# A change to a kernel

A Trainium2 kernel in raw Bass. Each change is traced through the code before it is run; then its result is given, and at the end why.

## The inputs

The reference program's inputs, by name, type and shape:

~~~text
x: float32 [8, 256, 1024]
itok_B_2_6: int32 [8]
itok_B_1_7: int32 [8]
L0_cond_W_gate: float32 [2752, 1024]
L0_cond_W_up: float32 [2752, 1024]
L0_cond_W_down: float32 [1024, 2752]
L0_cond_A_gate: float32 [1, 16, 16, 1024]
L0_cond_B_gate: float32 [1, 16, 2752, 16]
L0_cond_A_up: float32 [1, 16, 16, 1024]
L0_cond_B_up: float32 [1, 16, 2752, 16]
L0_cond_A_down: float32 [1, 16, 16, 2752]
L0_cond_B_down: float32 [1, 16, 1024, 16]
L1_cond_weight: float32 [1024, 1024]
L1_cond_bias: float32 [1024]
L1_cond_lora_a_weights: float32 [8, 16, 1024]
L1_cond_lora_b_weights: float32 [8, 1024, 16]
L1_cond_scaling_factors: float32 [8]
~~~

## The kernel

This version passes the check below. Parts that the changes do not touch are left out, as marked.

~~~python
from contextlib import ExitStack
import concourse.bass as bass
from concourse import mybir
F32 = mybir.dt.float32
F32R = mybir.dt.float32r
ACT = mybir.ActivationFunctionType
ALU = mybir.AluOpType
P = 128
Q = 32
NQ = P // Q
KT = 8
KP = KT // 2
TT = 512
T = 1024
HALVES = 2
RAW = 3
RING = 4
USES = {"P1": ["A11"], "P2": ["A12"], "P3": ["S4"], "P4": ["A22"], "P5": ["S1"], "P6": ["S2"], "P7": ["S3"],
        "N": ["N"], "C": ["S"], "D": [], "A0": [], "A1": [], "E11": [], "E21": [], "E12": [], "E22": [],
        "c1": ["A11"], "c": ["A12"], "d1": ["A21"], "d": ["A22"]}
# ... lines 21 to 23 left out
def build(nc, x, l0_index, l1_index, w_gate, w_up, w_down, a_gate, b_gate, a_up, b_up, a_down, b_down,
          w_out, bias_in, a_out, b_out, scale_in, out):
    NB, NS, H = x.shape
    F = w_gate.shape[0]
    R = a_gate.shape[2]
    HQ = H // NQ
    FB = 256
    FULL = F // P
    UNITS = FULL + 1
    ALL = HALVES * UNITS
    HC = P // 2
    BLOCKS = 11
    assert (NS, H, 2 * R, F, NB) == (256, KT * P, Q, FULL * P + HC, 8)
# ... lines 37 to 40 left out
    with ExitStack() as ctx:
        def sem(name):
            return ctx.enter_context(nc.semaphore(name))
        base = -(-nc.sbuf_base // 64) * 64
        ctx.enter_context(nc.sbuf_tensor("arena", [P, 212832 // 4], F32))
        def at(name, offset, shape, dtype=F32):
            return nc.alloc_sbuf_tensor_at(name, shape, dtype, offset=base + offset)
        XR = {r: at(f"X_{r}", 16384 * i, [P, 2, KP, TT], F32R) for i, r in enumerate(REGIONS)}
# ... lines 49 to 51 left out
        xs = [at("xs0", 204800, [P, 2, TT]), at("xs1", 147456, [P, 2, TT])]
# ... lines 53 to 55 left out
        raw_first = {"G": at("raw_gate", 190464, [P, 1024]), "U": at("raw_up", 194560, [P, 1024])}
        x_first = {n: at(f"x_first{n}", o, [P, 2048]) for n, o in ((2, 65536), (4, 65536 + 8192), (6, 32768))}
        s_sum = [at(f"s{j + 1}", 172032 + 2048 * j, [P, KP, P]) for j in range(4)]
        p1buf, qbuf, vbuf, c21buf, s1buf = (at(n, 180224 + 2048 * j, [P, TT]) for j, n in enumerate(
            ("p1buf", "qbuf", "vbuf", "c21buf", "s1buf")))
# ... lines 61 to 68 stand in the diff
        acts = [at(f"act{j}", o, [P, 2, HALVES * T], F32R) for j, o in enumerate(ACT_HOMES)]
        act_last = at("act_last", ACT_HOMES[0], [P, HALVES * T], F32R)
        Wd = [at(f"Wd{j}", o, [P, 2, 2, KT, P], F32R) for j, o in enumerate((98304, 172032))]
        turned = [at("turned0", 155648, [P, 1024]), at("turned1", 151552, [P, 1024])]
# ... lines 73 to 80 left out
        X1hi = [[at(f"X1hi{pr}{g}", o, [P, 4, T], F32R) for g, o in enumerate(homes)]
                for pr, homes in enumerate(((81920, 172032), (65536, 98304)))]
# ... lines 83 to 89 left out
        Bo = [at(f"Bo{j}", 198656 + 2048 * j, [96, 4, P], F32R) for j in range(2)]
        bo_turned = at("bo_turned", 202752, [Q, 512])
        zeros = at("zeros", 208896, [96, 2, HC])
        indices = at("indices", 209408, [1, 2 * NB], mybir.dt.int32)
# ... lines 94 to 99 stand in the diff
            return ps[2 * z + i // 2][:, (i % 2) * TT:(i % 2 + 1) * TT]
        def x_slot(kq, name):
            part = xt[kq][:, :, :].rearrange("p (j e) t -> p j e t", e=2)
            row, col = int(name[1]) - 1, int(name[2]) - 1
            return part[:, :, row, col * TT:(col + 1) * TT]
# ... lines 105 to 149 left out
        def stages_of(u):
# ... lines 151 to 156 left out
            if u == FULL:
                return ["P1", "N", "P2", "C"]
# ... lines 159 to 164 left out
        for U in range(ALL):
# ... lines 166 to 168 left out
        ITEMS = [(U, item, s) for U, s in STAGES for item in USES[s]]
        w_at = {(U, item): n for n, (U, item, _) in enumerate(ITEMS)}
        w_hi, w_lo = sem("w_hi"), sem("w_lo")
        first_full = {"G": sem("first_gate"), "U": sem("first_up")}
# ... lines 173 to 176 left out
        ag_turned, b_turned, bf_hi, bf_lo = (sem(n) for n in ("ag_turned", "b_turned", "bf_hi", "bf_lo"))
# ... lines 178 to 181 left out
        act_stored = [sem(f"act_stored{c}") for c in range(2)]
        t_copied, t_summed, t_masked, t_hi, t_lo = (sem(n) for n in (
            "t_copied", "t_summed", "t_masked", "t_hi", "t_lo"))
# ... lines 185 to 190 stand in the diff
            for U in range(ALL):
                h, u = divmod(U, UNITS)
                if u == 0:
                    if h == 1:
                        order += [("x", 1, 6), ("x", 1, 7)]
                    order += [("Ag", h, 1), ("G", U + 1), ("b", h, 0), ("U", U + 1)]
                    continue
                if u < FULL:
                    order.append(("G", U + 1))
# ... lines 200 to 207 left out
                if h == 0 and u == FULL - 1:
                    order += [("G", U + 2), ("x", 1, 4), ("x", 1, 5)]
# ... lines 210 to 226 left out
        def dmas(item):
# ... lines 228 to 233 left out
            return 8 if item[0] == "G" and half_tile(item[1]) else 4
# ... lines 235 to 237 left out
        for n, item in enumerate(RAW_ORDER):
# ... lines 239 to 256 left out
        def wait_w_low(eng, U, item):
            eng.wait_ge(w_lo, w_at[U, item] + 1)
# ... lines 259 to 304 left out
        C_PAIRS = [2, 0] + [(3, 2, 1, 0)[m % 4] for m in range(2 * KT - 2)]
# ... lines 306 to 313 left out
        def wait_turned(eng, item):
            kind = item[0]
            if kind == "G":
# ... lines 317 to 329 left out
        def w_places(U, item):
            slot = ring[w_at[U, item] % RING]
            if item[0] == "A":
                buf = TG if item[1] == "1" else TU
                src = buf[:, :, :].rearrange("p (j e) m -> p e j m", e=2)[:, int(item[2]) - 1]
            else:
                src = s_sum[{"S": 0, "N": 1}[item] if len(item) == 1 else int(item[1]) - 1][:, :, :]
            return src, slot[:, 0, :, :], slot[:, 1, :, :]
        def item_places(item, g):
            src = turned[t_at[item] % 2]
            ks = slice(4 * g, 4 * g + 4)
            if item[0] == "D":
                _, bb, e = item
                c, cols = (g, e) if bb < BLOCKS - 1 else (e, g)
                homes = [Wd[bb % 2][:, c, l, :, cols * 64:(cols + 1) * 64].rearrange("p k (q i) -> p q k i", q=2)
                         for l in range(2)]
                return src[:, g * 512:(g + 1) * 512].rearrange("p (q k i) -> p q k i", q=2, k=KT), homes[0], homes[1]
            if item[0] == "Al":
                return (src[:, :].rearrange("p (k w r) -> p k w r", k=KT, w=4)[:, ks],
# ... lines 349 to 357 stand in the diff
            elif u == FULL - 1:
# ... lines 359 to 365 stand in the diff
                eng.dma_start(raw_first[kind][c * Q:(c + 1) * Q, :].rearrange("i (q m) -> i q m", q=NQ),
                              rows[:, 0:2 * NQ:2, c * HQ:(c + 1) * HQ]).then_inc(first_full[kind], 16)
        def ag_rows(eng, buf, filled, w, rows_of):
            for b, row in enumerate(rows_of):
                rows = (a_gate[0], a_up[0])[w][bass.ds(row, 1), :, :].rearrange("o r m -> (o r) m")
                for q in range(NQ):
                    eng.dma_start(buf[q * Q + b * R:q * Q + (b + 1) * R, w * HQ:(w + 1) * HQ],
                                  rows[:, q * HQ:(q + 1) * HQ]).then_inc(filled, 16)
        def store_out(eng, m, c, qs=range(NQ)):
            k, pr = divmod(m, 2)
            eng.wait_ge(out_turned, (k // 2 * 2 + pr) * 2 + c + 1)
            for q in qs:
                col = q * HQ + (k - 1) * Q
                rows = out_tokens[pr * T + c * TT:pr * T + (c + 1) * TT, col:col + 2 * Q]
                eng.dma_start(rows.rearrange("(t i) m -> i t m", i=Q), ct[c][q * Q:(q + 1) * Q, :, :]
# ... lines 381 to 383 left out
        def _(eng):
# ... lines 385 to 392 left out
            def turn_tile(item):
                kind, U = item
                if U == 0:
                    eng.wait_ge(first_full[kind], NQ * 16)
# ... lines 397 to 399 left out
                if kind == "G":
                    if U > 0:
                        wait_w_low(eng, U - 1, "A12")
# ... lines 403 to 413 left out
                V.transpose(dst[:, :, :].rearrange("p k (q i) -> p k q i", q=NQ),
                            src[:, :].rearrange("p (q k i) -> p k q i", q=NQ, k=KT)).then_inc(done, 1)
# ... lines 416 to 422 left out
                    name = {1: "S", 2: "N"}[i] if half_tile(V_) else f"S{i}"
                    wait_w_low(eng, V_, name)
            def sums(U, which):
# ... lines 426 to 428 left out
                for i in which:
# ... lines 430 to 436 left out
                    elif i == 2:
# ... lines 438 to 440 left out
                        V.tensor_tensor(s2, s1, a11, ALU.subtract).then_inc(s_ready[1], 1)
# ... lines 442 to 446 left out
            def sums_half_tile(U):
# ... lines 448 to 454 left out
                V.tensor_scalar(s_sum[1][:, :, :], a11, -1.0, None, ALU.mult).then_inc(s_ready[1], 1)
            def turn_x(item):
                kind, h, n = item
                if kind == "x" and h == 0 and n >= 2:
                    first = n // 2 * 2
                    eng.wait_ge(x_first_full[first], NQ * 16)
# ... lines 461 to 475 left out
            def x_sum(h, name, kq):
# ... lines 477 to 498 left out
                V.tensor_tensor(out_, in0, in1, ALU.subtract).then_inc(x_sums.up((h, name, kq)), 1)
            def x_low(h, name, kq):
                eng.wait_ge(x_hi.sem, x_hi.after((h, name, kq)))
                V.tensor_tensor(x_home(name, kq, 1), x_source(name, kq), x_home(name, kq, 0).bitcast(F32),
                                ALU.subtract).then_inc(x_lo_d.up((h, name, kq)), 1)
            def turn_ag(item):
                _, h, p = item
# ... lines 506 to 508 left out
                elif h == 1:
                    eng.wait_ge(bf_lo, UNITS)
                V.transpose(ts[:, :].rearrange("p (k w i) -> p w k i", k=KT, w=2),
                            src[:, 0:512].rearrange("p (w k i) -> p w k i", k=KT, w=2)).then_inc(ag_turned, 1)
            def turn_b(item):
                _, h, b = item
                src = take(item)
                each = 8 if b < BLOCKS - 1 else 6
                eng.wait_ge(bf_lo, h * UNITS + 2 * b)
                if b == 0:
                    eng.wait_ge(ag_lo, 2 * h + 2)
                for p in range(2):
                    last = V.transpose(
                        ts[0:2 * Q, p * FB:p * FB + Q * each].rearrange("p (i j) -> p j i", j=each),
# ... lines 523 to 552 stand in the diff
                wait_stage(eng, U, "P6")
                V.tensor_tensor(qbuf[:, :], p1buf[:, :], bank(U % 2, "b"), ALU.add).then_inc(q_done, 1)
            def add_v(U):
                wait_stage(eng, U, "P7")
                eng.wait_ge(act_stored[1], 16 * U)
                V.tensor_tensor(vbuf[:, :], p1buf[:, :], bank(U % 2, "b"), ALU.add).then_inc(v_done, 1)
                eng.wait_ge(v_done, seven_half(U))
                V.tensor_tensor(vbuf[:, :], vbuf[:, :], bank(U % 2, "c"), ALU.add).then_inc(c22_done, 1)
            def add_v_third(U):
# ... lines 562 to 564 left out
                V.tensor_tensor(vbuf[:, :], qbuf[:, :], bank(U % 2, "c"), ALU.add).then_inc(v_done, 1)
            def add_c22_third(U):
                wait_stage(eng, U, "P7")
                eng.wait_ge(v_done, seven_half(U))
                V.tensor_tensor(vbuf[:, :], vbuf[:, :], bank(U % 2, "b"), ALU.add).then_inc(c22_done, 1)
            def add_c22(U):
                wait_stage(eng, U, "D")
                eng.wait_ge(c22_done, seven(U))
                V.tensor_tensor(vbuf[:, :], vbuf[:, :], bank(U % 2, "d"), ALU.add).then_inc(c22d_done, 1)
            def first_act(U):
# ... lines 575 to 577 left out
                V.tensor_tensor(c21buf[:, :], before[:, :], bank(U % 2, "b"), ALU.add).then_inc(c21_done, 1)
                eng.wait_ge(c21_done, seven(U))
                eng.wait_ge(silu1_done, U + 1)
                V.tensor_tensor(c21buf[:, :], c21buf[:, :], s1buf[:, :], ALU.mult).then_inc(act1_done, 1)
            def add_c12(U):
                wait_stage(eng, U, "P3")
                eng.wait_ge(q_done, seven_half(U))
                V.tensor_tensor(qbuf[:, :], qbuf[:, :], bank(U % 2, "c"), ALU.add).then_inc(c12_done, 1)
            def second_act(U):
                rows = slice(0, HC if half_tile(U) else P)
# ... lines 588 to 592 left out
                V.tensor_tensor(vbuf[rows, :], vbuf[rows, :], qbuf[rows, :], ALU.mult).then_inc(act2_done, 1)
            def plain_act1(U):
# ... lines 595 to 597 left out
                if U % UNITS == 0:
                    eng.wait_ge(t_lo, U // UNITS * 4 + 4)
                V.tensor_tensor(c21buf[:, :], s1buf[:, :], bank(U % 2, "b"), ALU.mult).then_inc(act1_done, 1)
            def plain_act2(U):
# ... lines 602 to 604 left out
                V.tensor_tensor(vbuf[:, :], qbuf[:, :], bank(U % 2, "d"), ALU.mult).then_inc(act2_done, 1)
            def half_tile_first(U):
                c11 = bank(U % 2, "a")
                eng.wait_ge(silu1_done, U + 1)
                eng.wait_ge(act_stored[0], 16 * U)
                V.tensor_tensor(c21buf[0:HC, :], s1buf[0:HC, :], c11[HC:P, :], ALU.mult).then_inc(act1_done, 1)
            def half_tile_second(U):
                c = bank(U % 2, "c")
# ... lines 613 to 615 left out
                V.tensor_tensor(qbuf[0:HC, :], p1buf[0:HC, :], c[0:HC, :], ALU.add).then_inc(q_done, 1)
                eng.wait_ge(act_stored[1], 16 * U)
                V.tensor_tensor(vbuf[0:HC, :], p1buf[HC:P, :], c[HC:P, :], ALU.add).then_inc(v_done, 1)
            def first_unit(U):
# ... lines 620 to 631 left out
                turn_tile(("G", U + 1))
                x_sum(h, "T1", 0)
                x_sum(h, "T2", 0)
                turn_b(("b", h, 0))
# ... lines 636 to 649 stand in the diff
            def second_unit(U):
                h = U // UNITS
                turn_tile(("G", U + 1))
                turn_tile(("U", U + 1))
# ... lines 654 to 659 left out
                turn_b(("b", h, 1))
                plain_act1(U)
                x_sum(h, "T4", 0)
# ... lines 663 to 669 stand in the diff
                add_q(U)
                x_low(h, "T3", 1)
                sums(U, (3,))
# ... lines 673 to 675 left out
                turn_tile(("G", U + 1))
                turn_tile(("U", U + 1))
                sums(U + 1, (1, 2))
# ... lines 679 to 685 stand in the diff
                h, u = divmod(U, UNITS)
                if not plain(U - 1):
                    second_act(U - 1)
                add_q(U)
                turn_tile(("G", U + 1))
                if u + 1 < FULL:
                    turn_tile(("U", U + 1))
# ... lines 693 to 698 left out
                if u in SPILL_UNITS:
                    turn_x(("y", h, SPILL_UNITS.index(u)))
                add_v(U)
# ... lines 702 to 708 stand in the diff
                        turn_x(("x", 1, 2 * (u - 18) + j))
                if h == 0 and u == FULL - 1:
                    turn_tile(("G", U + 2))
# ... lines 712 to 721 left out
                    turn_tile(("U", U + 1))
# ... lines 723 to 732 left out
            def turn_item(item):
# ... lines 734 to 739 left out
                elif n == 1:
                    wait_w_low(eng, ALL - 1, "A12")
# ... lines 742 to 762 left out
                else:
                    V.transpose(dst[:, :].rearrange("p (k q i) -> p k q i", k=KT, q=NQ),
                                src[:, :].rearrange("p (q k i) -> p k q i", q=NQ, k=KT)).then_inc(it_turned, 1)
            def bd_low(p):
                eng.wait_ge(it_hi.sem, it_hi.after((("Bd", p), 0)))
                V.tensor_tensor(Bd[p][2 * Q:3 * Q, :, :].rearrange("p k (q i) -> p q k i", q=NQ),
                                turned[t_at["Bd", p] % 2][0:Q, :].rearrange("p (q k i) -> p q k i", q=NQ, k=KT),
                                Bd[p][0:Q, :, :].rearrange("p k (q i) -> p q k i", q=NQ).bitcast(F32),
                                ALU.subtract).then_inc(bd_lo, 1)
            def turn_ad(bb):
# ... lines 773 to 775 left out
                for w in range(4):
                    for q in range(NQ):
                        groups = (slice(q, q + 5 - q // 2 * 2, 4 - q // 2 * 2) if bb == BLOCKS - 1 else
                                  slice(2 * q, 2 * q + 2))
                        last = V.transpose(
                            Ad_turned[q * Q:(q + 1) * Q, :, w, :],
                            Ad_raw[w * Q:(w + 1) * Q, :].rearrange("p (z i) -> p z i", i=Q)[:, groups, :])
                last.then_inc(ad_turned, 1)
            def add_down(s):
# ... lines 785 to 787 left out
                if k == "t" and bb == BLOCKS - 1:
                    eng.wait_ge(td_before, pr + 1)
                    for p in range(2):
                        one, part = tw_down[:, pr * T:][:, p * TT:(p + 1) * TT], src[:, p * TT:(p + 1) * TT]
# ... lines 792 to 795 left out
                elif k == "t":
                    cols = slice(pr * T, (pr + 1) * T)
# ... lines 798 to 812 left out
            def td_mask(pr):
                eng.wait_ge(td_summed, 3 * pr + 2)
                eng.wait_ge(b_added.sem, b_added.after((BLOCKS - 1, "t", pr)))
                for p in range(2):
                    one = tw_down[:, pr * T:][:, p * TT:(p + 1) * TT].rearrange("p (b t) -> p b t", b=2)
                    V.tensor_tensor(one, one, pick_half[:, 0:2].unsqueeze(2).to_broadcast([Q, 2, NS]), ALU.mult
                                    ).then_inc(td_masked, 1)
            def last_low(pr):
                cols = slice(pr * T, (pr + 1) * T)
# ... lines 822 to 824 left out
            def td_first(pr):
                cols = slice(pr * T, (pr + 1) * T)
                eng.wait_ge(td_copied, pr + 1)
                V.tensor_tensor(tw_down[:, cols], tw_down[:, cols], tacc[0:Q, cols], ALU.add).then_inc(td_before, 1)
            def td_low(pr, p):
                cols = slice(pr * T + p * TT, pr * T + (p + 1) * TT)
# ... lines 831 to 856 left out
            def last_block():
                for s in B_CLOSE[-18:]:
                    _, k, pr = s
# ... lines 860 to 890 left out
            def to_sum(pr):
                cols = slice(pr * T, (pr + 1) * T)
# ... lines 893 to 896 left out
                one = tw_out[:, :].rearrange("p (b t) -> p b t", b=4)
                V.tensor_tensor(one, one, pick_scale[:, 4 * pr:4 * pr + 4].unsqueeze(2).to_broadcast([Q, 4, NS]),
                                ALU.mult).then_inc(to_masked, 1)
            def to_low(pr):
                cols = slice(pr * T, (pr + 1) * T)
# ... lines 902 to 924 left out
            def add_out(m):
                k, pr = divmod(m, 2)
                one = co[pr][:, k % 2, :]
# ... lines 928 to 934 left out
            def last_out(m):
                k, pr = divmod(m, 2)
                eng.wait_ge(co_before, m + 1)
                for c in range(2):
                    one = co[pr][:, k % 2, c * TT:(c + 1) * TT]
# ... lines 940 to 971 left out
            turn_tile(("G", 0))
            turn_x(("x", 0, 1))
            turn_tile(("U", 0))
# ... lines 975 to 998 left out
        def _(sp):
            l0, l1 = {}, {}
            def batch_indices(table, batches):
                found, rows = ((l0, a_gate.shape[1]), (l1, a_out.shape[0]))[table]
# ... lines 1003 to 1010 left out
            def load_rows(item, w, group, step):
                buf, filled = slot(item)
                rows = w.rearrange("(g i) m -> i g m", i=Q)
# ... lines 1014 to 1017 left out
            def load_half_tile(item):
                buf, filled = slot(item)
                first = FULL * P // Q
                for w, weights in enumerate((w_gate, w_up)):
                    rows = weights.rearrange("(g i) m -> i g m", i=Q)
# ... lines 1023 to 1034 left out
            def load_x(item):
                _, h, n = item
# ... lines 1037 to 1048 left out
            def load_ag(item):
                _, h, p = item
# ... lines 1051 to 1053 left out
            def load_b(item):
                _, h, b = item
# ... lines 1056 to 1062 left out
            def load_down(item):
                _, bb, e = item
                buf, filled = slot(item)
                rows = w_down.rearrange("(g i) f -> i g f", i=Q)
# ... lines 1067 to 1083 left out
            def load_al(item):
                buf, filled = slot(item)
                for b in range(NB):
                    rows = a_out[bass.ds(l1[b], 1), :, :].rearrange("o r m -> (o r) m")
# ... lines 1088 to 1108 left out
            def load_act(t):
# ... lines 1110 to 1116 left out
                rows = P if t < FULL else HC
# ... lines 1118 to 1179 left out
        def _(eng):
            A = nc.scalar
# ... lines 1182 to 1189 left out
            made = [0]
            def w_high(U, item):
# ... lines 1192 to 1194 left out
                if n >= RING:
                    earlier, _, stage_ = ITEMS[n - RING]
# ... lines 1197 to 1205 left out
                src, hi, _ = w_places(U, item)
                A.activation(hi, src, ACT.Copy).then_inc(w_hi, 1)
# ... lines 1208 to 1217 left out
            def x_high(h, name, kq):
# ... lines 1219 to 1230 left out
                A.activation(x_home(name, kq, 0), x_source(name, kq), ACT.Copy).then_inc(x_hi.up((h, name, kq)), 1)
            def copy_p1(U):
                wait_stage(eng, U, "P1")
                if U % UNITS == PLAIN:
                    eng.wait_ge(t_lo, U // UNITS * 4 + 4)
                else:
                    eng.wait_ge(c21_done, seven(U - 1))
                A.activation(p1buf[:, :], bank(U % 2, "a"), ACT.Copy).then_inc(p1_done, 1)
            def silu_first(U):
                rows = slice(0, HC if half_tile(U) else P)
                wait_stage(eng, *c11_stage(U))
                eng.wait_ge(act1_done, U)
                A.activation(s1buf[rows, :], bank(U % 2, "a")[rows, :], ACT.Silu).then_inc(silu1_done, 1)
            def silu_second(U):
                rows = slice(0, HC if half_tile(U) else P)
# ... lines 1246 to 1249 left out
                A.activation(qbuf[rows, :], qbuf[rows, :], ACT.Silu).then_inc(silu2_done, 1)
            def silu_plain(U):
                wait_stage(eng, U, "E12")
                eng.wait_ge(act2_done, U)
                if U % UNITS == 0:
                    eng.wait_ge(t_lo, U // UNITS * 4 + 4)
                A.activation(qbuf[:, :], bank(U % 2, "c"), ACT.Silu).then_inc(silu2_done, 1)
            def store_act(U):
                h, u = divmod(U, UNITS)
                rows = slice(0, HC if half_tile(U) else P)
                for c, (done, buf) in enumerate(((act1_done, c21buf), (act2_done, vbuf))):
                    eng.wait_ge(done, U + 1)
                    eng.dma_start(act_d[u, rows, h * T + c * TT:h * T + (c + 1) * TT], buf[rows, :]
# ... lines 1263 to 1266 left out
                              xt[0][:, :, :]).then_inc(spilled, 16)
            def b_high(U):
                u = U % UNITS
# ... lines 1270 to 1281 stand in the diff
                wait_stage(eng, h * UNITS, f"A{p}")
                if h == 1:
# ... lines 1284 to 1290 stand in the diff
                for w in range(2):
# ... lines 1292 to 1299 stand in the diff
                    x_high(h, "B22", 0)
                    silu_second(U - 1)
                x_high(h, "B11", 1)
# ... lines 1303 to 1309 left out
                w_high(U + 1, "A11")
                w_high(U + 1, "A12")
# ... lines 1312 to 1322 left out
            def second_unit(U):
# ... lines 1324 to 1327 left out
                w_high(U + 1, "A11")
                silu_first(U)
                store_act(U - 1)
                w_high(U + 1, "S2")
                silu_plain(U)
                b_high(U + 1)
                w_high(U + 1, "S1")
                x_high(h, "T3", 0)
                x_high(h, "T3", 1)
                w_high(U + 1, "A12")
            def third_unit(U):
# ... lines 1339 to 1344 left out
                w_high(U, "S3")
# ... lines 1346 to 1406 left out
            def act_high(t, pr):
                cols = slice(pr * T, (pr + 1) * T)
# ... lines 1409 to 1420 left out
            def last_high(pr):
                cols = slice(pr * T, (pr + 1) * T)
# ... lines 1423 to 1425 left out
            def item_high(item):
# ... lines 1427 to 1447 left out
                for g in range(2):
                    src, hi, _ = item_places(item, g)
                    A.activation(hi, src, ACT.Copy).then_inc(it_hi.up((item, g)), 1)
            def bd_high(p):
# ... lines 1452 to 1460 left out
                for r in range(2):
                    last = A.activation(Bd[p][r * Q:(r + 1) * Q, :, :].rearrange("p k (q i) -> p q k i", q=NQ),
                                        src, ACT.Copy)
                last.then_inc(it_hi.up((("Bd", p), 0)), 1)
            def ad_high(bb):
# ... lines 1466 to 1470 left out
                A.activation(Ad[bb % 2][:, :, :, 0, :], Ad_turned[:, :, :, :], ACT.Copy).then_inc(ad_hi, 1)
            def td_copy(pr):
                cols = slice(pr * T, (pr + 1) * T)
                eng.wait_ge(b_added.sem, b_added.after((BLOCKS - 2, "t", pr)))
                eng.wait_ge(act_lo.sem, act_lo.after((ACT_TILES - 1, 1)))
                A.activation(tw_down[:, cols], tacc[Q:2 * Q, cols], ACT.Copy).then_inc(td_copied, 1)
            def td_high(pr):
                for p in range(2):
                    cols = slice(pr * T + p * TT, pr * T + (p + 1) * TT)
                    eng.wait_ge(td_masked, 2 * pr + p + 1)
                    eng.wait_ge(last_lo, pr + 1)
                    A.activation(Td[0:Q, cols], tw_down[:, cols], ACT.Copy)
                    A.activation(Td[2 * Q:3 * Q, cols], tw_down[:, cols], ACT.Copy).then_inc(td_hi, 1)
            def x1_high(pr, k):
# ... lines 1485 to 1489 left out
                A.activation(X1hi[pr][k // 4][:, k % 4, :], acc[pr][:, k, :], ACT.Copy).then_inc(x1_hi, 1)
            def bo_high(k):
# ... lines 1492 to 1496 left out
                for r in range(2):
                    last = A.activation(Bo[k % 2][r * Q:(r + 1) * Q, :, :],
                                        bo_turned[:, :].rearrange("p (w m) -> p w m", w=4), ACT.Copy)
                last.then_inc(bo_hi, 1)
            def to_copy(pr):
# ... lines 1502 to 1504 left out
                A.activation(tw_out[:, :], ps[A_PAIRS[pr]][Q:2 * Q, :], ACT.Copy).then_inc(to_copied, 1)
            def to_high(pr):
                cols = slice(pr * T, (pr + 1) * T)
                eng.wait_ge(to_masked, pr + 1)
                A.activation(To[0:Q, cols], tw_out[:, :], ACT.Copy)
                A.activation(To[2 * Q:3 * Q, cols], tw_out[:, :], ACT.Copy).then_inc(to_hi, 1)
            w_high(0, "A11")
            w_high(0, "A12")
            x_high(0, "B11", 0)
            x_high(0, "B21", 0)
            w_high(0, "A21")
            w_high(0, "A22")
            ag_rows(eng, raw[n % RAW], raw_full[n % RAW], 1, first_rows)
# ... lines 1518 to 1523 stand in the diff
                    first_unit(U)
                elif u < PLAIN:
                    second_unit(U)
# ... lines 1527 to 1586 left out
            for c in range(2):
                eng.wait_ge(out_stored[c], KT * NQ * 16)
        @block.gpsimd
        def _(eng):
            G = nc.gpsimd
            for q in range(NQ):
                eng.dma_start(bias[q * Q:(q + 1) * Q, :],
                              bias_in.rearrange("(q k i) -> q i k", q=NQ, k=KT)[q],
# ... lines 1595 to 1604 left out
            G.tensor_scalar(pick_half[:, :], pick[:, :], 0.5, None, ALU.mult).then_inc(pick_ready, 1)
            made = [0]
            def w_low(U, item):
                n = w_at[U, item]
                assert n == made[0]
                made[0] += 1
                eng.wait_ge(w_hi, n + 1)
                src, hi, low = w_places(U, item)
                G.tensor_tensor(low, src, hi.bitcast(F32), ALU.subtract).then_inc(w_lo, 1)
            def x_low(h, name, kq):
                eng.wait_ge(x_hi.sem, x_hi.after((h, name, kq)))
                G.tensor_tensor(x_home(name, kq, 1), x_source(name, kq), x_home(name, kq, 0).bitcast(F32),
                                ALU.subtract).then_inc(x_lo_p.up((h, name, kq)), 1)
            def ag_low(h, p):
                eng.wait_ge(ag_hi, 2 * h + p + 1)
                G.tensor_tensor(AG[p][:, :, :, 1, :], ts[:, :].rearrange("p (k w r) -> p k w r", k=KT, w=2),
                                AG[p][:, :, :, 0, :].bitcast(F32), ALU.subtract).then_inc(ag_lo, 1)
            def first_unit(U):
                h = U // UNITS
                if h == 0:
                    for item in ("A11", "A12", "A21", "A22"):
                        w_low(U, item)
                else:
                    w_low(U, "A21")
                    w_low(U, "A22")
                x_low(h, "B22", 0)
                ag_low(h, 0)
                x_low(h, "B21", 1)
                x_low(h, "B22", 1)
# ... lines 1634 to 1647 stand in the diff
                G.tensor_tensor(acts[t % 3][:, 1, cols], stage[t % 2][:, cols],
                                acts[t % 3][:, 0, cols].bitcast(F32), ALU.subtract
                                ).then_inc(act_lo.up((t, pr)), 1)
            def item_low(item):
                for g in range(2):
                    eng.wait_ge(it_hi.sem, it_hi.after((item, g)))
                    src, hi, low = item_places(item, g)
                    last = G.tensor_tensor(low, src, hi.bitcast(F32), ALU.subtract)
                last.then_inc(it_lo.up(item), 1)
            def ad_low(bb):
                eng.wait_ge(ad_hi, bb + 1)
                G.tensor_tensor(Ad[bb % 2][:, :, :, 1, :], Ad_turned[:, :, :, :],
                                Ad[bb % 2][:, :, :, 0, :].bitcast(F32), ALU.subtract).then_inc(ad_lo, 1)
            def x1_low(pr, k):
                eng.wait_ge(x1_hi, pr * KT + k + 1)
                G.tensor_tensor(X1lo[pr][:, k, :], acc[pr][:, k, :],
                                X1hi[pr][k // 4][:, k % 4, :].bitcast(F32), ALU.subtract).then_inc(x1_lo_p, 1)
            for U in range(ALL):
# ... lines 1666 to 1669 left out
                    second_unit(U)
                elif u == PLAIN:
                    third_unit(U)
# ... lines 1673 to 1684 stand in the diff
                    w_low(U + 1, "A12")
            act_low(0, 0)
            act_low(1, 0)
# ... lines 1688 to 1708 left out
            G.tensor_tensor(pick_scale[:, :], scale_row[:, :], pick[:, :], ALU.mult).then_inc(pick_ready, 1)
# ... lines 1710 to 1712 left out
        def _(eng):
# ... lines 1714 to 1716 left out
            def product(U, item, region, dst, js=range(KP), start=True, stop=True):
                slot = ring[w_at[U, item] % RING]
                for j in js:
                    for wl, xl in THREE:
                        last = matmul(dst, slot[:, wl, j, :], XR[region][:, xl, j, :],
                                      start=start and j == js[0] == 0 and (wl, xl) == (0, 0),
                                      stop=stop and j == KP - 1 and (wl, xl) == (1, 0))
                return last
            def adapter(U, w, p, dst, start=False):
                h = U // UNITS
                eng.wait_ge(bf_lo, U + 1)
                eng.wait_ge(t_lo, 4 * h + 2 * p + w + 1)
                return matmul(dst, Bf[U % 2][:, w, p, :], Tm[w][:, p * TT:(p + 1) * TT], start=start, stop=True)
# ... lines 1730 to 1736 left out
            def up(U, name, last):
                last.then_inc(pe_a.up((U, name)), 1)
# ... lines 1739 to 1757 left out
            def a_product(U, p, kq):
# ... lines 1759 to 1764 left out
                for k in range(4 * kq, 4 * kq + 4):
                    region = XR[f"B{k % 2 + 1}{p + 1}"]
                    for l in range(2):
                        last = matmul(dst, AG[p][:, k, :, :, :].rearrange("p w l r -> p (w l r)"),
# ... lines 1769 to 1771 left out
            def plain_part(U, name, dst, row, chunk, kq):
                h = U // UNITS
                for e in range(2):
# ... lines 1775 to 1777 left out
                    last = product(U, item, region, dst, range(2 * kq, 2 * kq + 2), start=(e == 0), stop=False)
                return last
            def chunk2(U, name, dst, row, js, start):
                for e in range(2):
# ... lines 1782 to 1785 left out
                    last = product(U, item, region, dst, js, start=(start and e == 0), stop=False)
# ... lines 1787 to 1927 left out
            def down_tile(dst, s, c, stop):
                bb, k, pr = s
                act = acts[(2 * bb + c) % 3]
                for wl, xl in THREE:
# ... lines 1932 to 1934 left out
                    for p in range(2):
                        last = matmul(dst[:, tok(p)], Wd[bb % 2][:, c, wl, k, :], act[:, xl, pr * T:][:, tok(p)],
# ... lines 1937 to 1943 left out
            def down_adapter(s):
# ... lines 1945 to 1947 left out
                for p in range(2):
                    if k == 0:
                        eng.wait_ge(td_lo, 2 * pr + p + 1)
                    last = matmul(dst[:, tok(p)], Bd[2 * pr + p][:, k, :], Td[:, pr * T:][:, tok(p)], stop=True)
                last.then_inc(pe_b.up(s), 1)
            def t_down(s):
                bb, _, pr = s
                dst = open_pair(s)
                eng.wait_ge(ad_lo, bb + 1)
                for p in range(2):
                    for c in range(2):
                        stationary = Ad[bb % 2][:, c, 2 * pr + p, :, :].rearrange("p l r -> p (l r)")
                        if 2 * bb + c < FULL:
                            for l in range(2):
                                last = matmul(dst[0:2 * Q, tok(p)], stationary,
                                              acts[(2 * bb + c) % 3][:, l, pr * T:][:, tok(p)],
                                              start=(c == 0 and l == 0), stop=(c == 1 and l == 1))
                        else:
                            last = matmul(dst[0:2 * Q, tok(p)], stationary, act_last[:, pr * T:][:, tok(p)],
                                          stop=True)
                last.then_inc(pe_b.up(s), 1)
            def down_block(bb):
# ... lines 1970 to 1974 left out
                for s in B_OPEN:
                    if s[0] != bb:
                        continue
                    _, k, pr = s
# ... lines 1979 to 1986 left out
            def last_block(bb):
# ... lines 1988 to 1990 left out
                for s in B_OPEN[-18:]:
                    _, k, pr = s
# ... lines 1993 to 2006 left out
            def out_products(m):
# ... lines 2008 to 2021 left out
                for chunks in (((0,), (1,)) if m == 2 * KT - 1 else ((0, 1),)):
                    for kk in range(KT):
                        if k == 0:
                            wait_x1_low(eng, kk, pr)
                        for wl, xl in THREE:
                            src = X1lo[pr][:, kk, :] if xl else X1hi[pr][kk // 4][:, kk % 4, :]
                            for p in chunks:
                                last = matmul(dst[:, tok(p)], Wo[k % 2][:, wl, kk, :], src[:, tok(p)],
# ... lines 2030 to 2035 left out
            def t_out(pr):
# ... lines 2037 to 2039 left out
                for kk in range(KT):
                    for p in range(2):
                        stationary = Al[:, kk, 2 * pr + p, :, :].rearrange("p l r -> p (l r)")
                        for l in range(2):
                            src = X1lo[pr][:, kk, :] if l else X1hi[pr][kk // 4][:, kk % 4, :]
                            last = matmul(dst[0:2 * Q, tok(p)], stationary, src[:, tok(p)],
# ... lines 2046 to 2104 left out
~~~

## The check

Each version is built for the chip and then run in the instruction-level simulator with its race detector on. The run must end, and the outputs must be finite and agree with the reference within bounds. A version can fail by a data race, a semaphore race, a deadlock, NaN or inf, wrong values, a read of memory that it has not written, or a refusal by the build. The simulator fills memory that was never written with NaN and refuses most reads of bytes that still belong to an earlier tile. The race detector takes semaphore waits and drains, with what follows from them, as order. Queue order serves between TensorE's matmuls and transposes, except in the row-tile case below; on another engine it does not order a compute instruction's write after an earlier compute instruction's read, whatever the distance. It also counts as data races, when nothing orders them, two engines on one PSUM bank and 32-partition quadrant, reads included; two matmuls from different row tiles of one tiling mode into one bank and quadrant; and two Pool instructions in which different Q7 cores both read or both write the same 16 partitions, the cores being counted from each operand's start partition. A wait on an engine's compute instruction covers its earlier compute instructions. Most reads of SBUF or PSUM bytes last written under another tensor's name are refused, padding included.

## Change 1, to the kernel above

~~~diff
--- before.py
+++ after.py
@@ -61,8 +61,13 @@
         AG = [at(f"AG{p}", 172032 + 4096 * (1 - p), [P, KT, 2, 2, Q], F32R) for p in range(2)]
         Tm = [at("Tm_g", 190464, [96, T], F32R), at("Tm_u", 194560, [96, T], F32R)]
         Bf = [at(f"Bf{j}", 198656 + 2048 * j, [96, 2, 2, P], F32R) for j in range(2)]
+        b_round = at("b_round", 209664, [2 * Q, 256], F32R)
+        TM_LO = (slice(Q, 2 * Q), slice(0, Q))
+        TM_HI = ((slice(0, Q), slice(2 * Q, 3 * Q)), (slice(Q, 2 * Q), slice(2 * Q, 3 * Q)))
+        BF_LO = (slice(0, Q), slice(Q, 2 * Q))
+        BF_HI = ((slice(Q, 2 * Q), slice(2 * Q, 3 * Q)), (slice(0, Q), slice(2 * Q, 3 * Q)))
         ts = at("ts", 202752, [P, 512])
-        tw = at("tw", 180224, [Q, 2, 2, TT])
+        tw = at("tw", 180224, [2 * Q, 2, TT])
         acc = [at(f"acc{j}", 32768 * j, [P, KT, T]) for j in range(2)]
         stage = [at(f"stage{j}", 114688 + 8192 * j, [P, HALVES * T]) for j in range(2)]
         ACT_HOMES = [65536, 81920, 131072]
@@ -94,6 +99,7 @@
         bias = at("bias", 209472, [P, KT])
         scale_row, pick, pick_half, pick_scale = (at(n, 209504 + 32 * j, [Q, NB]) for j, n in enumerate(
             ("scale_row", "pick", "pick_half", "pick_scale")))
+        pick_both = at("pick_both", 209632, [2 * Q, 2])
         ps = [ctx.enter_context(nc.psum_tensor(f"ps{j}", [P, T], F32)) for j in range(4)]
         def bank(z, name):
             i = "abcd".index(name)
@@ -185,6 +191,7 @@
         indices_loaded, bias_loaded, scale_loaded, zeros_set, pick_set, pick_ready = (sem(n) for n in (
             "indices_loaded", "bias_loaded", "scale_loaded", "zeros_set", "pick_set", "pick_ready"))
         spilled = sem("spilled")
+        pick_wide = sem("pick_wide")
         SPILL_UNITS = [3, 4, 5, 6, 9, 10, 11, 12]
         def raw_order():
             order = [("x", 0, 0), ("x", 0, 1), ("Ag", 0, 0)]
@@ -349,9 +356,9 @@
                         Al[:, ks, :, 0, :], Al[:, ks, :, 1, :])
             wo = Wo[item[1] % 2]
             return src[:, :].rearrange("p (k m) -> p k m", k=KT)[:, ks, :], wo[:, 0, ks, :], wo[:, 1, ks, :]
-        def b_places(u, w, source, to, also):
+        def b_places(u, w, source, to):
             src = ts[source, :].rearrange("p (r f) -> p r f", r=2)
-            homes = [Bf[u % 2][rows, w, :, :] for rows in (to, also)]
+            homes = [Bf[u % 2][to, w, :, :]]
             if u < FULL - 1:
                 src = src.rearrange("p r (q c i) -> p r q c i", q=NQ, c=2)[:, :, :, u % 2, :]
                 homes = [home.rearrange("p r (q i) -> p r q i", q=NQ) for home in homes]
@@ -359,7 +366,13 @@
                 src = src[:, :, 0:P]
             else:
                 src, homes = src[:, :, P:P + HC], [home[:, :, w * HC:(w + 1) * HC] for home in homes]
-            return src, homes[0], homes[1]
+            return src, homes[0]
+        def b_rounded(u, rows):
+            if u < FULL - 1:
+                return b_round[rows, :].rearrange("p (r q i) -> p r q i", r=2, q=NQ)
+            if u == FULL - 1:
+                return b_round[rows, :].rearrange("p (r f) -> p r f", r=2)
+            return b_round[rows, 0:2 * HC].rearrange("p (r f) -> p r f", r=2)
         def load_first(eng, kind, w):
             rows = w.rearrange("(g i) m -> i g m", i=Q)
             for c in range(NQ):
@@ -523,30 +536,22 @@
                         src[0:2 * Q, p * FB:(p + 1) * FB].rearrange("p (b j r) -> p j b r", b=2, r=R)[
                             :, 0:each, :, :])
                 last.then_inc(b_turned, 1)
-            def b_low(U):
-                u = U % UNITS
-                eng.wait_ge(bf_hi, U + 1)
-                for w in range(2):
-                    rows = slice(w * Q, (w + 1) * Q)
-                    src, dst, hi = b_places(u, w, rows, slice(2 * Q, 3 * Q), rows)
-                    last = V.tensor_tensor(dst, src, hi.bitcast(F32), ALU.subtract)
-                last.then_inc(bf_lo, 1)
             def t_sum(h, p, w):
                 n = h * 4 + 2 * p + w + 1
-                one = tw[:, p, w, :]
+                one = tw[w * Q:(w + 1) * Q, p, :]
                 src = bank(1, "dc"[p])[2 * w * Q:(2 * w + 1) * Q, :]
                 eng.wait_ge(t_copied, n)
-                eng.wait_ge(pick_ready, 1)
+                eng.wait_ge(pick_wide, 2)
                 V.tensor_tensor(one, one, src, ALU.add).then_inc(t_summed, 1)
                 eng.wait_ge(t_summed, n)
                 one = one.rearrange("p (b t) -> p b t", b=2)
-                V.tensor_tensor(one, one, pick_half[:, 0:2].unsqueeze(2).to_broadcast([Q, 2, NS]), ALU.mult
-                                ).then_inc(t_masked, 1)
+                V.tensor_tensor(one, one, pick_both[w * Q:(w + 1) * Q, :].unsqueeze(2).to_broadcast([Q, 2, NS]),
+                                ALU.mult).then_inc(t_masked, 1)
             def t_low(h, p, w):
                 cols = slice(p * TT, (p + 1) * TT)
                 eng.wait_ge(t_hi, h * 4 + 2 * p + w + 1)
-                V.tensor_tensor(Tm[w][Q:2 * Q, cols], tw[:, p, w, :], Tm[w][0:Q, cols].bitcast(F32), ALU.subtract
-                                ).then_inc(t_lo, 1)
+                V.tensor_tensor(Tm[w][TM_LO[w], cols], tw[w * Q:(w + 1) * Q, p, :],
+                                Tm[w][w * Q:(w + 1) * Q, cols].bitcast(F32), ALU.subtract).then_inc(t_lo, 1)
             def add_q(U):
                 eng.wait_ge(p1_done, seven_half(U))
                 eng.wait_ge(act2_done, U)
@@ -636,14 +641,12 @@
                 turn_tile(("U", U + 1))
                 x_low(h, "T1", 0)
                 x_sum(h, "T1", 1)
-                b_low(U)
                 for p in range(2):
                     for w in range(2):
                         t_sum(h, p, w)
                 for p in range(2):
                     for w in range(2):
                         t_low(h, p, w)
-                b_low(U + 1)
                 x_low(h, "T2", 0)
                 x_low(h, "T1", 1)
                 x_sum(h, "T2", 1)
@@ -663,7 +666,6 @@
                 x_sum(h, "T4", 1)
                 sums(U + 1, (4,))
                 plain_act2(U)
-                b_low(U + 1)
                 x_low(h, "T3", 0)
             def third_unit(U):
                 h = U // UNITS
@@ -679,7 +681,6 @@
                 add_c22_third(U)
                 add_c22(U)
                 sums(U + 1, (3, 4))
-                b_low(U + 1)
                 first_act(U)
                 add_c12(U)
             def unit(U):
@@ -702,7 +703,6 @@
                 if u + 1 < FULL:
                     sums(U + 1, (4,))
                 add_c22(U)
-                b_low(U + 1)
                 first_act(U)
                 if h == 0 and u in (18, 19):
                     for j in range(2):
@@ -1270,12 +1270,15 @@
                 eng.wait_ge(b_turned, U // UNITS * BLOCKS + u // 2 + 1)
                 if U >= 2:
                     wait_stage(eng, *last_stage(U - 2))
+                src, _ = b_places(u, 0, slice(0, 2 * Q), slice(0, 2 * Q))
+                if U >= 1:
+                    eng.wait_ge(bf_lo, U)
+                A.activation(b_rounded(u, slice(0, 2 * Q)), src, ACT.Copy)
                 for w in range(2):
                     if u == FULL:
                         A.activation(Bf[u % 2][:, w, :, (1 - w) * HC:(2 - w) * HC], zeros[:, :, :], ACT.Copy)
-                    for r in range(2):
-                        rows = slice(r * Q, (r + 1) * Q)
-                        src, home, _ = b_places(u, w, slice(w * Q, (w + 1) * Q), rows, rows)
+                    for rows in BF_HI[w]:
+                        src, home = b_places(u, w, slice(w * Q, (w + 1) * Q), rows)
                         last = A.activation(home, src, ACT.Copy)
                 last.then_inc(bf_hi, 1)
             def t_copy(h, p):
@@ -1284,7 +1287,7 @@
                     for c in range(2):
                         eng.wait_ge(act_stored[c], 16 * UNITS)
                 for w in range(2):
-                    A.activation(tw[:, p, w, :], bank(1, "dc"[p])[(2 * w + 1) * Q:(2 * w + 2) * Q, :], ACT.Copy
+                    A.activation(tw[w * Q:(w + 1) * Q, p, :], bank(1, "dc"[p])[(2 * w + 1) * Q:(2 * w + 2) * Q, :], ACT.Copy
                                  ).then_inc(t_copied, 1)
             def t_high(h, p):
                 cols = slice(p * TT, (p + 1) * TT)
@@ -1292,8 +1295,9 @@
                     eng.wait_ge(t_masked, 4 * h + 2 * p + w + 1)
                     if h == 1:
                         wait_stage(eng, FULL, "C")
-                    A.activation(Tm[w][0:Q, cols], tw[:, p, w, :], ACT.Copy)
-                    A.activation(Tm[w][2 * Q:3 * Q, cols], tw[:, p, w, :], ACT.Copy).then_inc(t_hi, 1)
+                    for rows in TM_HI[w]:
+                        last = A.activation(Tm[w][rows, cols], tw[w * Q:(w + 1) * Q, p, :], ACT.Copy)
+                    last.then_inc(t_hi, 1)
             def first_unit(U):
                 h = U // UNITS
                 if h == 1:
@@ -1518,6 +1522,9 @@
             x_high(0, "B12", 0)
             x_high(0, "B22", 0)
             eng.wait_ge(zeros_set, 1)
+            eng.wait_ge(pick_ready, 1)
+            for w in range(2):
+                A.activation(pick_both[w * Q:(w + 1) * Q, :], pick_half[:, 0:2], ACT.Copy).then_inc(pick_wide, 1)
             for U in range(ALL):
                 u = U % UNITS
                 if u == 0:
@@ -1634,14 +1641,30 @@
                 ag_low(h, 1)
                 for item in ("A11", "A12", "A21", "A22"):
                     w_low(U + 1, item)
+                b_low(U)
+                b_low(U + 1)
             def second_unit(U):
-                for item in ("A11", "S2", "S1", "A12"):
-                    w_low(U + 1, item)
+                w_low(U + 1, "A11")
+                w_low(U + 1, "S2")
+                b_low(U + 1)
+                w_low(U + 1, "S1")
+                w_low(U + 1, "A12")
             def third_unit(U):
                 for item in ("S4", "S3", "A22"):
                     w_low(U, item)
-                for item in ("A11", "S2", "S1", "S3"):
+                w_low(U + 1, "A11")
+                b_low(U + 1)
+                for item in ("S2", "S1", "S3"):
                     w_low(U + 1, item)
+            def b_low(U):
+                u = U % UNITS
+                eng.wait_ge(bf_hi, U + 1)
+                eng.wait_ge(w_lo, made[0])
+                for w in range(2):
+                    src, dst = b_places(u, w, BF_LO[w], BF_LO[w])
+                    last = G.tensor_tensor(dst, src, b_rounded(u, BF_LO[w]).bitcast(F32), ALU.subtract)
+                last.then_inc(bf_lo, 1)
+                eng.wait_ge(bf_lo, U + 1)
             def act_low(t, pr):
                 cols = slice(pr * T, (pr + 1) * T)
                 eng.wait_ge(act_hi.sem, act_hi.after((t, pr)))
@@ -1673,12 +1696,16 @@
                 elif u < FULL - 1:
                     for item in ("A12", "A22", "S4"):
                         w_low(U, item)
-                    for item in ("A11", "S2", "S1", "S3"):
+                    w_low(U + 1, "A11")
+                    b_low(U + 1)
+                    for item in ("S2", "S1", "S3"):
                         w_low(U + 1, item)
                 elif u == FULL - 1:
                     for item in ("A12", "A22", "S4"):
                         w_low(U, item)
-                    for item in ("A11", "N", "A12", "S"):
+                    w_low(U + 1, "A11")
+                    b_low(U + 1)
+                    for item in ("N", "A12", "S"):
                         w_low(U + 1, item)
                 elif h == 0:
                     w_low(U + 1, "A11")
~~~

### Trace

1. The hunks, in order.
- Hunk 1: adds `b_round` (209664, [64, 256], 1024 bytes) and the row tables `TM_LO`, `TM_HI`, `BF_LO`, `BF_HI`. `tw` becomes [64, 2, 512].
- Hunk 2: adds `pick_both` at 209632, [64, 2].
- Hunk 3: adds semaphore `pick_wide`.
- Hunk 4: `b_places` returns one home, and `b_rounded` is new.
- Hunk 5: `b_low` leaves VectorE; `t_sum` and `t_low` use rows by `w`.
- Hunks 6 to 9: four functions lose their VectorE `b_low` calls.
- Hunks 10 to 12: ScalarE `b_high` also writes `b_round` and waits on `bf_lo`; `t_copy` and `t_high` use new rows.
- Hunk 13: ScalarE fills `pick_both`.
- Hunks 14 and 15: Pool gets `b_low` and its calls.

2. Space. `pick_scale` starts at 209504+96 = 209600 and ends at 209632. `pick_both` takes 8 bytes, to 209640. `b_round` takes 209664 to 210688. The arena is 212832 bytes, so both fit. No printed tensor lies there; the omitted allocation lines cannot be checked.

3. Do the three row groups still give hi·hi + hi·lo + lo·hi? `adapter` contracts 96 rows of `Bf` with 96 rows of `Tm`.
- w=0: `Tm` is hi, lo, hi and `Bf` is lo, hi, hi. The products are lo·hi, hi·lo, hi·hi.
- w=1: `Tm` is lo, hi, hi and `Bf` is hi, lo, hi. The products are again one of each.
Every row group is written, so the sum is unchanged.

4. Shapes of `b_rounded`.
- u < FULL-1: `src` is [64, 2, 4, 32] and `b_round` splits 256 into 2·4·32.
- u = FULL-1: [64, 2, 128] against 2·128.
- u = FULL: [64, 2, 64] against `0:2 * HC` = 128 = 2·64.
With `BF_LO[w]` the rows are w·32 in `ts`, `b_round` and `Bf`. At FULL the home is columns w·64 on, and the zeros cover `(1 - w) * HC` on. All agree.

5. `b_round` lifetime. ScalarE writes it in `b_high(U)` after `eng.wait_ge(bf_lo, U)`. Pool increments `bf_lo` after both subtractions of U-1, so the earlier reads are finished. Pool reads after `eng.wait_ge(bf_hi, U + 1)`, and the rounding copy is an earlier ScalarE instruction than the one that increments. Reads, writes and the writer's own rewrite are ordered.

6. `Bf` and `ts`. Pool writes `Bf` after `bf_hi`, and ScalarE reached that after `wait_stage(eng, *last_stage(U - 2))`, so TensorE has finished with the slot. VectorE rewrites `ts` in `turn_b` after `bf_lo >= h*UNITS + 2b`. That count now says Pool has read, and through `bf_hi` that ScalarE has read too. `turn_ag` at h=1 waits `bf_lo` at `UNITS`. Closed.

7. Pool cores. `b_low` with w=1 starts at partition 32, so cores 0 and 1 serve partitions 32 to 63, which cores 2 and 3 serve in a 128-row `w_low`. The Trainium skill's GPSIMD page says consecutive Pool instructions are no barrier between cores. Before `b_low` stands `eng.wait_ge(w_lo, made[0])`: at U=0, made is 4+4 = 8, and eight increments precede it. It also covers the earlier `x_low` and `ag_low`. Afterwards stands `eng.wait_ge(bf_lo, U + 1)`. Inside, w=0 touches partitions 0–31 and w=1 touches 32–63. No partition is shared by different cores unordered.

8. `tw`. It now spans 180224 to 184320 on 64 partitions, the bytes of `p1buf` and `qbuf`; before, it also lay over `vbuf` and `c21buf` on 32 partitions. Can a user of rows 32–63 slip through? In the first half `silu_plain(0)` waits `t_lo` 4 before writing `qbuf`, and `copy_p1` at PLAIN waits `t_lo` too. For h=1 `t_copy` waits `act_stored[c]` at `16 * UNITS`, which follows the last act that used `qbuf` and `p1buf`. Closed.

9. Operands of the t chain. `t_sum` adds SBUF rows w·32 to PSUM rows 2w·32, with only one SBUF tensor input. The mask multiply has both SBUF inputs at w·32. `t_low` has both at w·32, and `Tm[w]` rows w·32 are hi for either w. All are legal starts. PSUM quadrants read are as before: 1 and 3 on ScalarE, 0 and 2 on VectorE.

10. `pick_both`. ScalarE waits `pick_ready` 1, writes rows 0–31 and 32–63 with one increment each, and VectorE waits `pick_wide` 2. `td_mask` still reads `pick_half` on VectorE; the old `pick_ready` wait is gone, but `pick_wide` follows ScalarE's wait on it, so the order carries. Closed.

11. Counting `bf_lo`. Pool at U=0 does `b_low(0)`, `b_low(1)`; `second_unit(1)` gives 2; `third_unit` and a middle unit give U+1; u=FULL-1 gives FULL; u=FULL gives none. The next `first_unit` starts at UNITS. The sequence is unbroken, with one incrementing engine.

12. Can the new waits form a ring in `second_unit`? ScalarE: `w_high` A11, S2, `b_high(U + 1)`, S1, A12. Pool: A11, S2, `b_low(U + 1)`, S1, A12. The orders match. `b_high(2)` needs `bf_lo` 2, which Pool gave in `first_unit`. VectorE's `turn_b(("b", h, 1))` needs the same 2, with no dependence on later VectorE work visible.

13. Ordinary units. Pool waits for `b_high(U + 1)` right after A11. ScalarE's order there is left out. `w_high` items of U+1 may run ahead of Pool by the four-slot ring, and A11, S2, S1, S3 fill just four, so Pool standing at `b_low` does not stop them through the ring. No cycle shows.

14. `first_unit` is tighter. Pool reaches `b_low(U)` only after `w_low(U + 1, "A22")`. That needs ScalarE's A22 copy, whose ring slot needs stage "d" of U on TensorE. Should ScalarE run `b_high(U + 1)` (waiting `bf_lo` U+1) before that copy, or TensorE run E11 of U (an adapter) before "d", the engines would lock. The ScalarE tail after `w_high(U + 1, "A12")` and the stage list are left out. The U=0 products use z=0 banks and the t sums use z=1 banks, so products before adapters are possible. The printed lines show no cycle.

15. Weighing. Row tables, shapes, counts, Pool core waits and buffer reuse all close. The riskiest new access is Pool's partition-32 read and write in `b_low`, closed by `eng.wait_ge(w_lo, made[0])` and the trailing `bf_lo` wait. The one open danger is a deadlock in `first_unit`, resting on unprinted order. The forecast is a pass.

Verdict before the run: it passes the check (chance of passing: 72 in 100).

### Result

The version passed the check. It also gave the right result on a Trainium2 chip.

## Why change 1 passed

A near version failed with a data race:

~~~text
RaceCondition: Serialization hazard (Pool instruction with Q7 core 2 reading SBUF partitions 32-47 then Pool instruction with Q7 core 0 reading SBUF partitions 32-47): the earlier instruction is Pool instruction #27 and engine Pool is only synchronized with Pool instructions through #23 when the current instruction issues; two Q7 cores both reading, or both writing, the same 16 SBUF partitions at the same time can corrupt data and hang the Pool engine (seen on trn2 hardware). Make the Pool engine wait for the earlier instruction's completion before it issues the current one.
Earlier instruction:
[cut]
~~~

From that version to this one:

~~~diff
--- before.py
+++ after.py
@@ -1660,8 +1660,10 @@
                 u = U % UNITS
                 eng.wait_ge(bf_hi, U + 1)
+                eng.wait_ge(w_lo, made[0])
                 for w in range(2):
                     src, dst = b_places(u, w, BF_LO[w], BF_LO[w])
                     last = G.tensor_tensor(dst, src, b_rounded(u, BF_LO[w]).bitcast(F32), ALU.subtract)
                 last.then_inc(bf_lo, 1)
+                eng.wait_ge(bf_lo, U + 1)
             def act_low(t, pr):
                 cols = slice(pr * T, (pr + 1) * T)
~~~

The easiest place to break is the subtraction moved to Pool. `b_low` with w=1 uses `BF_LO[1]`, partitions 32 to 63. Counted from that start, Q7 core 0 serves 32–47. In a 128-partition instruction such as `w_low`, core 2 serves them. `eng.wait_ge(bf_hi, U + 1)` orders ScalarE's copies but not Pool's own latest work. `eng.wait_ge(w_lo, made[0])` does: `made[0]` counts every `w_low` issued, and a wait on one covers the Pool instructions before it.

The near version lacks that line and the trailing `eng.wait_ge(bf_lo, U + 1)`. Its message names core 2 then core 0 both reading 32–47, with Pool synchronized only through #23 while the earlier instruction is #27. That fits a full-height subtraction followed by the w=1 half of `b_low`; the pair is likely, as the operands are cut off. The trailing wait guards the mirror case, `b_low` followed by a full-height `w_low`; dropping it alone was not run.

The rule comes from the message and the check. The GPSIMD page of the Trainium skill adds that consecutive Pool instructions are no barrier between cores.

The trace in hindsight. The forecast was right. Step 7 decided it, naming both waits and the partition-32 start; at U=0 the count of 4+4 = 8 is correct.

Step 1 miscounts the diff: "Hunk 4: `b_places` returns one home, and `b_rounded` is new" covers the fourth and fifth hunks, and "Hunks 14 and 15: Pool gets `b_low`" are the fifteenth and sixteenth of 16. Nothing later rests on it.

The sums of steps 2, 4, 8 and 11 hold on recount. Steps 2, 13 and 14 left doubts on unprinted allocations, ScalarE order and stage order; the passing run settles that no deadlock or overlap is reported. Step 12 has the same limit for VectorE.

To carry over. When work on a slice starting at a partition other than 0 moves to Pool beside full-height instructions, count the Q7 cores from each operand's start and look for a Pool completion wait both before and after it.
